# A change to a kernel

A Trainium2 kernel in Tile for eight cores. Each change is traced through the code before it is run; then its result is given, and at the end why.

## The inputs

From the reference program:

~~~python
kernel_name = 'mk_seq_preln_d1_jaxref_r4_0e1c33'
~~~

The reference program's inputs, by name, type and shape, before any split over the cores:

~~~text
L0_attn_x: bfloat16 [4, 2048, 256]
L0_attn_Wq: bfloat16 [256, 256]
L0_attn_Wm: bfloat16 [256, 256]
L0_attn_W1: bfloat16 [256, 512]
L0_attn_W2: bfloat16 [512, 256]
L0_attn_g1: bfloat16 [256]
L0_attn_b1: bfloat16 [256]
L0_attn_g2: bfloat16 [256]
L0_attn_b2: bfloat16 [256]
L0_ffn_sim_matrix: bfloat16 [256, 8]
L0_ffn_gates: bfloat16 [8]
L0_ffn_q_proj: bfloat16 [8, 256, 128]
L0_ffn_k_proj: bfloat16 [8, 256, 128]
L0_ffn_v_proj: bfloat16 [8, 256, 128]
L0_ffn_o_proj: bfloat16 [8, 128, 256]
~~~

## The kernel

This version passes the check below.

~~~python
import numpy as np
import ml_dtypes
import concourse.bass as bass
from concourse import library_config, mybir
from concourse.libnrt import PhysicalAddress, get_dma_mask_from_physical, logical_to_physical_core_id
BF = mybir.dt.bfloat16
F32 = mybir.dt.float32
U32 = mybir.dt.uint32
ET = mybir.EngineType
AF = mybir.ActivationFunctionType
OP = mybir.AluOpType
AX = mybir.AxisListType
LN_EPS = 1e-5
ATTN_EPS = 1e-6
NORM_EPS = 1e-12
def input_shard_spec():
    return {"L0_attn_x": (("core_a", "core_b"), None, None)}
def _phys(node, lg):
    return logical_to_physical_core_id(lg % 128, node, trn_type="TRN2")
def _route(arm, rank):
    node = arm.node_id_4 & 1
    src = _phys(node, arm.logical)
    dst = _phys(node, arm.logical - arm.logical % 8 + rank)
    pa = PhysicalAddress.from_phys(dst)
    return dict(pid=pa.pnc, routing_id=arm.pa.rid, dma_engine_mask=get_dma_mask_from_physical(src, dst))
def _incs_at_zero(arm):
    node = arm.node_id_4 & 1
    base = arm.logical
    return sum(
        bin(get_dma_mask_from_physical(_phys(node, base + q), _phys(node, base))).count("1")
        for q in range(1, 8)
    )
def kernel(tc, ins, outs):
    nc = tc.nc
    out = outs[0]
    V, A, T, G, S = nc.vector, nc.scalar, nc.tensor, nc.gpsimd, nc.sync
    eye = np.eye(128, dtype=np.float32)
    jm = np.full((128, 128), 1.0 / 256, np.float32)
    blk = np.kron(np.eye(4, dtype=np.float32), np.ones((32, 32), np.float32))
    cst_np = np.concatenate([eye, eye - jm, -jm, blk, np.ones((128, 2), np.float32)], 1)
    cst_d = nc.inline_tensor(cst_np.astype(ml_dtypes.bfloat16), name="cst_tab")
    low = np.where(np.tril(np.ones((128, 128))) > 0, 0.0, -1e30)
    dm_np = np.stack([np.concatenate([low, np.full((128, 128), -1e30 if hh == 0 else 0.0)], 1) for hh in range(2)])
    dm_d = nc.inline_tensor(dm_np.astype(ml_dtypes.bfloat16), name="dm_tab")
    NC_ = cst_np.shape[1]
    with (
        tc.sbuf_pool(name="w", bufs=1) as wp,
        tc.sbuf_pool(name="tmp", bufs=2) as tp,
        tc.psum_pool(name="ps", bufs=2) as pp,
    ):
        def psA(dt=F32, shape=(128, 1024)):
            return pp.tile(list(shape), dt, tag="A", bufs=2, name="psA")
        def psB(dt=F32, shape=(128, 512)):
            return pp.tile(list(shape), dt, tag="B", bufs=3, name="psB")
        def psL(dt=F32, shape=(128, 512)):
            return pp.tile(list(shape), dt, tag="L", bufs=1, name="psL")
        xin = ins["L0_attn_x"]
        x = wp.tile([128, 8, 256], BF, name="x", tag="s3")
        hs = S.partition_id() % 2
        xv = xin[0].rearrange("(i h p) c -> p h i c", h=2, p=128)
        for ch in range(2):
            S.dma_start(
                out=x[:, ch * 4:ch * 4 + 4],
                in_=xv[:, bass.ds(hs, 1), ch * 4:ch * 4 + 4].rearrange("p h i c -> p (h i) c"),
            )
        cst = wp.tile([128, NC_], BF, name="cst")
        A.dma_start(out=cst[:], in_=cst_d[:, :])
        wq = wp.tile([128, 2, 256], BF, name="wq")
        A.dma_start(out=wq[:], in_=ins["L0_attn_Wq"].rearrange("(k p) n -> p k n", p=128))
        wm = wp.tile([128, 2, 256], BF, name="wm")
        S.dma_start(out=wm[:], in_=ins["L0_attn_Wm"].rearrange("(k p) n -> p k n", p=128))
        w2 = wp.tile([128, 4, 256], BF, name="w2")
        S.dma_start(out=w2[:], in_=ins["L0_attn_W2"].rearrange("(k p) n -> p k n", p=128))
        rows = wp.tile([128, 4, 256], BF, name="rows")
        for n, nm in enumerate(["g1", "g2", "b1", "b2"]):
            S.dma_start(out=rows[:, n], in_=ins["L0_attn_" + nm][:].partition_broadcast(128))
        w1 = wp.tile([128, 2, 512], BF, name="w1")
        S.dma_start(out=w1[:], in_=ins["L0_attn_W1"].rearrange("(k p) n -> p k n", p=128))
        sim = wp.tile([128, 2, 8], BF, name="sim")
        S.dma_start(out=sim[:], in_=ins["L0_ffn_sim_matrix"].rearrange("(p k) e -> p k e", k=2))
        gts = wp.tile([128, 8], BF, name="gts")
        S.dma_start(out=gts[:], in_=ins["L0_ffn_gates"][:].partition_broadcast(128))
        pw = []
        for nm in ["k_proj", "v_proj", "q_proj"]:
            w = wp.tile([128, 8, 2, 128], BF, name="w" + nm)
            S.dma_start(out=w[:], in_=ins["L0_ffn_" + nm].rearrange("e (p k) d -> p e k d", k=2))
            pw.append(w)
        wk, wv, wqp = pw
        wo = wp.tile([128, 8, 256], BF, name="wo")
        S.dma_start(out=wo[:], in_=ins["L0_ffn_o_proj"].rearrange("e d c -> d e c"))
        dmb = wp.tile([128, 2, 128], BF, name="dmb")
        S.dma_start(out=dmb[:].rearrange("p s c -> p (s c)"), in_=dm_d[bass.ds(hs, 1)].rearrange("h p c -> p (h c)"))
        G.load_library(library_config.all_libraries[10])
        A.preload_act_table_set("natural_log_exp_and_others")
        ident = cst[:, 0:128]
        cdiag = cst[:, 128:256]
        coff = cst[:, 256:384]
        bmask = cst[:, 384:512]
        bmask1 = cst[:, 384:513]
        VO = 512
        CW = 512 + 512
        kvs_r = wp.tile([128, 2, 129], F32, name="kvs_r")
        kvb = wp.tile([128, 2, CW], BF, name="kvb")
        kvr = wp.tile([128, 2, CW], BF, name="kvr")
        recv = wp.tile([128, 8, 8, 256], BF, name="recv")
        eps = wp.tile([128, 2], F32, name="eps")
        V.memset(eps[:, 0:1], LN_EPS)
        V.memset(eps[:, 1:2], ATTN_EPS)
        wdr = [tc.dram_tile([32, 128], BF, name=f"wdr{ch}") for ch in range(2)]
        def rsqrt(o, i, bias=None):
            if bias is None:
                A.activation(out=o, in_=i, func=AF.Ln)
            else:
                A.activation(out=o, in_=i, func=AF.Ln, bias=bias)
            r = A.activation(out=o, in_=o, func=AF.Exp, scale=-0.5)
            return getattr(r, "ins", r)
        with (
            tc.collective(replica_groups=[list(range(8))], shared_outs=[kvs_r[:], kvr[:], recv[:]], sems=11) as cc,
        ):
            wu = wp.tile([128, 512], BF, name="wu")
            V.memset(wu[:], 1.0)
            def warm(o, n):
                for _ in range(n):
                    T.matmul(o, lhsT=wu[:, 0:128], rhs=wu[:, 0:o.shape[-1]], start=True, stop=True, skip_group_check=True)
            mq = psL(F32, (128, 2, 256))
            warm(mq[:].rearrange("p m n -> p (m n)"), 8)
            for m in range(2):
                for k in range(2):
                    T.matmul(mq[:, m], lhsT=cdiag if k == m else coff, rhs=wq[:, k], start=(k == 0), stop=(k == 1))
            wqc = wp.tile([128, 2, 256], BF, name="wqc")
            A.copy(out=wqc[:], in_=mq[:])
            mv0 = wp.tile([128, 8, 2], F32, name="mv0")
            rs0 = wp.tile([128, 8], F32, name="rs0")
            xT = wp.tile([128, 2, 1024], BF, name="xT", tag="s1")
            vq = wp.tile([128, 8, 2, 130], BF, name="vq", tag="s4")
            V.memset(vq[:, :, :, 128:130], 1.0)
            feat = wp.tile([128, 8, 256], BF, name="feat", tag="s2")
            fT = wp.tile([128, 2, 1024], BF, name="fT")
            y = wp.tile([128, 8, 256], F32, name="y")
            ones = wp.tile([128, 128], BF, name="ones")
            G.memset(ones[:], 1.0)
            iot = wp.tile([128, 4, 8], U32, name="iot")
            for e in range(8):
                G.memset(iot[:, :, e], e)
            bsum = wp.tile([128, 256], F32, name="bsum")
            def stats0(ch):
                for it in range(ch * 4, ch * 4 + 4):
                    st = tp.tile([128, 6], F32, name="st", bufs=4)
                    V.bn_stats(out=st[:], in_=x[:, it])
                    V.bn_aggr(out=mv0[:, it], in_=st[:])
            def rstd0(ch):
                cs = slice(ch * 4, ch * 4 + 4)
                rsqrt(rs0[:, cs], mv0[:, cs, 1], eps[:, 0:1])
            def xtr(ch):
                xtp = psB(BF, (128, 2, 512))
                for j in range(4):
                    for k in range(2):
                        T.transpose(xtp[:, k, j * 128:(j + 1) * 128], x[:, ch * 4 + j, k * 128:(k + 1) * 128], ident)
                (A.copy if ch == 0 else V.tensor_copy)(out=xT[:, :, ch * 512:(ch + 1) * 512], in_=xtp[:])
            def qmm(ch):
                qs = []
                for j2 in range(2):
                    qp = psA(F32, (128, 4, 256)) if ch == 1 else (psB if j2 == 0 else psL)(F32, (128, 2, 256))
                    for j in range(2):
                        it = ch * 4 + j2 * 2 + j
                        for k in range(2):
                            T.matmul(qp[:, j], lhsT=xT[:, k, it * 128:(it + 1) * 128], rhs=wqc[:, k], start=(k == 0), stop=(k == 1))
                    qs.append(qp)
                return qs
            exs = [tp.tile([128, 4, 256], BF, name="ex") for _ in range(2)]
            def qexp(ch, qs):
                for j in range(4):
                    A.activation(out=exs[ch][:, j], in_=qs[j // 2][:, j % 2], func=AF.Exp, scale=rs0[:, ch * 4 + j:ch * 4 + j + 1])
            def qval(ch, qs, j, on_act):
                it = ch * 4 + j
                o = vq[:, it, :, 0:128]
                i_ = qs[j // 2][:, j % 2].rearrange("p (g d) -> p g d", g=2)
                if on_act:
                    A.activation(out=o, in_=i_, func=AF.Copy, scale=rs0[:, it:it + 1])
                else:
                    V.tensor_scalar(out=o, in0=i_, scalar1=rs0[:, it:it + 1], scalar2=None, op0=OP.mult)
            def qfeat(ch):
                cs = slice(ch * 4, ch * 4 + 4)
                ex = exs[ch]
                V.tensor_scalar(out=ex[:], in0=ex[:], scalar1=1.0, scalar2=None, op0=OP.min)
                V.scalar_tensor_tensor(
                    out=feat[:, cs].rearrange("p t (g d) -> p t g d", g=2), in0=vq[:, cs, :, 0:128], scalar=1.0,
                    in1=ex[:].rearrange("p t (g d) -> p t g d", g=2), op0=OP.add, op1=OP.max)
            def kvacc(ch):
                for it in range(ch * 4, ch * 4 + 4):
                    for g in range(2):
                        T.matmul(kvp[:, g * 129:(g + 1) * 129], lhsT=feat[:, it, g * 128:(g + 1) * 128], rhs=vq[:, it, g, 0:129],
                                 start=(it == 0 and g == 0), stop=(it == 7), skip_group_check=True)
            def ftr(ch):
                ftp = psB(BF, (128, 2, 512))
                for j in range(4):
                    for g in range(2):
                        T.transpose(ftp[:, g, j * 128:(j + 1) * 128], feat[:, ch * 4 + j, g * 128:(g + 1) * 128], ident)
                return ftp
            def xplus(it):
                G.tensor_tensor(out=y[:, it], in0=x[:, it], in1=bsum[:], op=OP.add)
            def mkbase(it):
                xn = tp.tile([128, 256], F32, name="xn")
                V.tensor_scalar(out=xn[:], in0=x[:, it], scalar1=mv0[:, it, 0:1], scalar2=rs0[:, it:it + 1], op0=OP.subtract, op1=OP.mult)
                G.tensor_tensor(out=y[:, it], in0=xn[:], in1=y[:, it], op=OP.add)
            G.tensor_tensor(out=bsum[:], in0=rows[:, 2], in1=rows[:, 3], op=OP.add)
            for it in range(8):
                xplus(it)
            xtr(0)
            stats0(0)
            xtr(1)
            rstd0(0)
            q0 = qmm(0)
            stats0(1)
            qexp(0, q0)
            rstd0(1)
            q1 = qmm(1)
            for j in range(4):
                qval(0, q0, j, False)
            qexp(1, q1)
            qval(1, q1, 0, False)
            qval(1, q1, 1, False)
            qval(1, q1, 2, True)
            qval(1, q1, 3, True)
            qfeat(0)
            wmT = wp.tile([128, 2, 256], BF, name="wmT")
            wtp = psB(BF, (128, 2, 256))
            for m in range(2):
                for k in range(2):
                    T.transpose(wtp[:, m, k * 128:(k + 1) * 128], wm[:, k, m * 128:(m + 1) * 128], ident)
            A.copy(out=wmT[:], in_=wtp[:])
            kvp = psB()
            warm(kvp[:], 8)
            kvacc(0)
            ftp0 = ftr(0)
            junk = wp.tile([128, 256], BF, name="junk")
            rsum = wp.tile([128, 6], F32, name="rsum")
            wmcg = wp.tile([128, 2, 256], BF, name="wmcg")
            w2cg = wp.tile([128, 4, 256], BF, name="w2cg")
            wsrc = [(wm[:, n], wmcg[:, n]) for n in range(2)] + [(w2[:, n], w2cg[:, n]) for n in range(4)]
            for n in range(1):
                A.activation(out=junk[:], in_=wsrc[n][0], func=AF.Copy, scale=-1.0 / 256, accum_out=rsum[:, n:n + 1])
            A.copy(out=fT[:, :, 0:512], in_=ftp0[:])
            wf = wp.tile([128, 2, 512], BF, name="wf", tag="s5")
            qfeat(1)
            kvacc(1)
            kvs = wp.tile([128, 2, 129], F32, name="kvs")
            V.tensor_tensor(out=kvs[:], in0=kvp[:, 0:258].rearrange("p (g d) -> p g d", g=2), in1=bmask1.unsqueeze(1).to_broadcast([128, 2, 129]), op=OP.mult)
            for arm in tc.SwitchCoreId([ET.Pool], n=256):
                cc.remote_dma(kvs_r[:], kvs[:], remote_sem=cc.sems[0], **_route(arm, (arm.logical % 8) ^ 1))
            ftp1 = ftr(1)
            A.copy(out=fT[:, :, 512:1024], in_=ftp1[:])
            for k in range(2):
                wfp = psB()
                for m in range(2):
                    T.matmul(wfp[:], lhsT=wmT[:, m, k * 128:(k + 1) * 128], rhs=w1[:, m], start=(m == 0), stop=(m == 1))
                A.copy(out=wf[:, k], in_=wfp[:])
            for n in range(1, 6):
                A.activation(out=junk[:], in_=wsrc[n][0], func=AF.Copy, scale=-1.0 / 256, accum_out=rsum[:, n:n + 1])
            sq = wp.tile([128, 2, 8], BF, name="sq")
            V.tensor_tensor(out=sq[:], in0=sim[:], in1=sim[:], op=OP.mult)
            snp = psL()
            for k in range(2):
                T.matmul(snp[:, 0:8], lhsT=ones[:], rhs=sq[:, k], start=(k == 0), stop=(k == 1))
            sg = wp.tile([128, 8], F32, name="sg")
            V.tensor_scalar(out=sg[:], in0=gts[:], scalar1=-80.0, scalar2=None, op0=OP.max)
            for n in range(3):
                V.tensor_scalar(out=wsrc[n][1], in0=wsrc[n][0], scalar1=rsum[:, n:n + 1], scalar2=None, op0=OP.add)
            cc.wait_inc(cc.sems[0], 16, acquire=[kvs_r[:]])
            kvbd = wp.tile([128, 2, 128], BF, name="kvbd")
            ksum = wp.tile([128, 2], F32, name="ksum")
            ksbd = wp.tile([128, 2, 128], BF, name="ksbd")
            V.tensor_tensor(out=ksum[:], in0=kvs[:, :, 128], in1=kvs_r[:, :, 128], op=OP.add)
            for g in range(2):
                V.tensor_scalar(out=ksbd[:, g], in0=bmask, scalar1=ksum[:, g:g + 1], scalar2=None, op0=OP.mult)
            V.tensor_tensor(out=kvbd[:], in0=kvs[:, :, 0:128], in1=kvs_r[:, :, 0:128], op=OP.add)
            for n in range(3, 6):
                V.tensor_scalar(out=wsrc[n][1], in0=wsrc[n][0], scalar1=rsum[:, n:n + 1], scalar2=None, op0=OP.add)
            for it in range(8):
                mkbase(it)
            msgT = [wp.tile([128, 2, 512], BF, name=f"msgT{ch}") for ch in range(2)]
            hT = [wp.tile([128, 4, 512], BF, name=f"hT{ch}", tag=f"s{ch + 1}") for ch in range(2)]
            def linden(ch):
                tk = slice(ch * 512, ch * 512 + 512)
                if ch == 0:
                    dps = [psB()[:] for _ in range(2)]
                else:
                    d2 = psA(F32, (128, 2, 512))
                    dps = [d2[:, g] for g in range(2)]
                for g in range(2):
                    T.matmul(dps[g], lhsT=ksbd[:, g], rhs=fT[:, g, tk], start=True, stop=True)
                dens = []
                for g in range(2):
                    den = tp.tile([128, 512], F32, name="den")
                    A.activation(out=den[:], in_=dps[g], func=AF.Ln, bias=eps[:, 1:2])
                    A.activation(out=den[:], in_=den[:], func=AF.Exp, scale=-1.0)
                    dens.append(den)
                return dens
            def linnum(ch, dens):
                tk = slice(ch * 512, ch * 512 + 512)
                nps = psA(F32, (128, 2, 512))
                if ch == 0:
                    warm(nps[:, 0], 8)
                for g in range(2):
                    T.matmul(nps[:, g], lhsT=kvbd[:, g], rhs=fT[:, g, tk], start=True, stop=True)
                for g in range(2):
                    V.tensor_tensor(out=msgT[ch][:, g], in0=nps[:, g], in1=dens[g][:], op=OP.mult)
            def mlp1(ch, jj):
                hp = psA(F32, (128, 2, 512))
                for j2 in range(2):
                    j4 = jj * 2 + j2
                    for k in range(2):
                        T.matmul(hp[:, j2], lhsT=wf[:, k, j4 * 128:(j4 + 1) * 128], rhs=msgT[ch][:, k], start=(k == 0), stop=(k == 1))
                if jj == 0 or ch == 1:
                    A.activation(out=hT[ch][:, jj * 2:jj * 2 + 2], in_=hp[:], func=AF.Relu)
                else:
                    V.tensor_scalar(out=hT[ch][:, jj * 2:jj * 2 + 2], in0=hp[:], scalar1=0.0, scalar2=None, op0=OP.max)
            ss = wp.tile([128, 2, 8], F32, name="ss")
            rr = wp.tile([128, 2, 8], F32, name="rr")
            mv2 = wp.tile([128, 8, 2], F32, name="mv2")
            rs2 = wp.tile([128, 8], F32, name="rs2")
            def half(i0, n, q, ps, on_act):
                ch = i0 // 4
                pc = ps(F32, (128, n, 256))
                if ch == 0:
                    warm(pc[:].rearrange("p u c -> p (u c)"), 1)
                src, wt, nk = (msgT[ch], wmcg, 2) if q == 0 else (hT[ch], w2cg, 4)
                for u in range(n):
                    j = i0 % 4 + u
                    for k in range(nk):
                        T.matmul(pc[:, u], lhsT=src[:, k, j * 128:(j + 1) * 128], rhs=wt[:, k], start=(k == 0), stop=(k == nk - 1))
                for p in range(0, n, 2):
                    for u in range(p, p + 2):
                        A.activation(out=junk[:], in_=pc[:, u], func=AF.Square, scale=1.0 / 16, accum_out=ss[:, q, i0 + u:i0 + u + 1])
                    last = rsqrt(rr[:, q, i0 + p:i0 + p + 2], ss[:, q, i0 + p:i0 + p + 2], eps[:, 0:1])
                    for u in range(p, p + 2):
                        it = i0 + u
                        tt = tp.tile([128, 256], F32, name="tt", bufs=4)
                        if on_act:
                            A.activation(out=tt[:], in_=pc[:, u], func=AF.Copy, scale=rr[:, q, it:it + 1])
                            G.tensor_tensor(out=tt[:], in0=tt[:], in1=rows[:, q], op=OP.mult)
                        else:
                            V.scalar_tensor_tensor(out=tt[:], in0=pc[:, u], scalar=rr[:, q, it:it + 1], in1=rows[:, q], op0=OP.mult, op1=OP.mult)
                        (G if q == 0 else V).tensor_tensor(out=y[:, it], in0=tt[:], in1=y[:, it], op=OP.add)
                    if q == 1:
                        for u in range(p, p + 2):
                            st = tp.tile([128, 6], F32, name="st", bufs=4)
                            V.bn_stats(out=st[:], in_=y[:, i0 + u])
                            V.bn_aggr(out=mv2[:, i0 + u], in_=st[:])
                return last
            wrt = wp.tile([128, 8, 8], BF, name="wrt")
            qT = wp.tile([128, 1024], BF, name="qT", tag="s5")
            wb = wp.tile([128, 2, 32, 128], BF, name="wb")
            bc = [128, 4, 8]
            zs = [wp.tile([128, 4, 256], BF, name=f"z{ch}") for ch in range(2)]
            zns = [wp.tile([128, 4], F32, name=f"zn{ch}") for ch in range(2)]
            rzs = [wp.tile([128, 4, 8], F32, name=f"rz{ch}") for ch in range(2)]
            zTs = [wp.tile([128, 2, 512], BF, name=f"zT{ch}") for ch in range(2)]
            Ls = [wp.tile([128, 4, 8], F32, name=f"L{ch}") for ch in range(2)]
            m8s = [wp.tile([128, 4, 8], F32, name=f"m8{ch}") for ch in range(2)]
            mfx = wp.tile([128, 2, 4, 8, 32], BF, name="mfx", tag="s3")
            G.memset(mfx[:], 0.0)
            mfs = [mfx[:, ch, :, :, 0] for ch in range(2)]
            def rstd2(i0, n):
                rsqrt(rs2[:, i0:i0 + n], mv2[:, i0:i0 + n, 1], eps[:, 0:1])
            nm2 = wp.tile([128, 8], F32, name="nm2")
            def zmk(it):
                if it < 4:
                    V.tensor_scalar(out=zs[it // 4][:, it % 4], in0=y[:, it], scalar1=mv2[:, it, 0:1], scalar2=rs2[:, it:it + 1], op0=OP.subtract, op1=OP.mult)
                else:
                    V.scalar_tensor_tensor(out=nm2[:, it:it + 1], in0=mv2[:, it, 0:1], scalar=-1.0, in1=rs2[:, it:it + 1], op0=OP.mult, op1=OP.mult)
                    A.activation(out=zs[it // 4][:, it % 4], in_=y[:, it], func=AF.Identity, scale=rs2[:, it:it + 1], bias=nm2[:, it:it + 1])
            def znorm(ch):
                cs = slice(ch * 4, ch * 4 + 4)
                zn = zns[ch]
                V.scalar_tensor_tensor(out=zn[:], in0=mv2[:, cs, 1], scalar=256.0, in1=rs2[:, cs], op0=OP.mult, op1=OP.mult)
                V.tensor_tensor(out=zn[:], in0=zn[:], in1=rs2[:, cs], op=OP.mult)
                V.tensor_scalar(out=zn[:], in0=zn[:], scalar1=NORM_EPS * NORM_EPS, scalar2=None, op0=OP.max)
            def znorm2(ch):
                rsqrt(zns[ch][:], zns[ch][:])
                V.tensor_tensor(out=rzs[ch][:], in0=zns[ch][:].unsqueeze(2).to_broadcast(bc), in1=rn[:].unsqueeze(1).to_broadcast(bc), op=OP.mult)
            psl = {}
            def zpair(pr):
                ch = pr // 2
                if pr % 2 == 0:
                    psl[ch] = psL()
                rstd2(pr * 2, 2)
                ztp = psB(BF, (128, 2, 256))
                warm(ztp[:, 0].bitcast(F32), 4)
                for u in range(2):
                    zmk(pr * 2 + u)
                if pr % 2 == 1:
                    znorm(ch)
                    znorm2(ch)
                for u in range(2):
                    j = (pr % 2) * 2 + u
                    zk = zs[ch][:, j].rearrange("p (c k) -> p k c", k=2)
                    for k in range(2):
                        T.transpose(ztp[:, k, u * 128:(u + 1) * 128], zk[:, k], ident)
                o = (pr % 2) * 256
                A.copy(out=zTs[ch][:, :, o:o + 256], in_=ztp[:])
                for u in range(2):
                    j = (pr % 2) * 2 + u
                    for k in range(2):
                        T.matmul(psl[ch][:, 256 + j * 8:256 + (j + 1) * 8], lhsT=zTs[ch][:, k, j * 128:(j + 1) * 128], rhs=sim[:, k], start=(k == 0), stop=(k == 1))
            def logits(ch):
                lp = psl[ch]
                L, m8 = Ls[ch], m8s[ch]
                key = tp.tile([128, 4, 8], F32, name="key")
                ku = key[:].bitcast(U32)
                vt = tp.tile([128, 4], F32, name="vt")
                def top():
                    for j in range(4):
                        V.max(out=m8[:, j], in_=key[:, j])
                return [
                    lambda: V.tensor_tensor(out=L[:], in0=lp[:, 256:288].rearrange("p (t e) -> p t e", e=8), in1=rzs[ch][:], op=OP.mult),
                    lambda: V.tensor_tensor(out=L[:], in0=L[:], in1=sg[:].unsqueeze(1).to_broadcast(bc), op=OP.subtract),
                    lambda: V.scalar_tensor_tensor(out=ku, in0=L[:].bitcast(U32), scalar=0xFFFFFFF8, in1=iot[:], op0=OP.bitwise_and, op1=OP.bitwise_or),
                    top,
                    lambda: V.scalar_tensor_tensor(out=vt[:], in0=m8[:, :, 0], scalar=0.0, in1=m8[:, :, 2], op0=OP.is_le, op1=OP.mult),
                    lambda: V.tensor_tensor(out=mfs[ch], in0=key[:], in1=vt[:].unsqueeze(2).to_broadcast(bc), op=OP.is_gt),
                ]
            gas = [wp.tile([128, 4, 8], F32, name=f"ga{ch}") for ch in range(2)]
            def weights1(ch):
                gx = tp.tile([128, 4], F32, name="gx")
                V.tensor_scalar(out=gx[:], in0=m8s[ch][:, :, 0], scalar1=0.0, scalar2=None, op0=OP.max)
                V.scalar_tensor_tensor(out=gas[ch][:], in0=Ls[ch][:], scalar=0.0, in1=gx[:].unsqueeze(2).to_broadcast(bc), op0=OP.max, op1=OP.subtract)
                A.activation(out=gas[ch][:], in_=gas[ch][:], func=AF.Exp)
            def weights2(ch):
                ga = gas[ch]
                V.tensor_tensor(out=ga[:], in0=ga[:], in1=mfs[ch], op=OP.mult)
                gs = tp.tile([128, 4], F32, name="gs")
                V.reduce_sum(out=gs[:], in_=ga[:], axis=AX.X)
                V.reciprocal(out=gs[:], in_=gs[:])
                V.tensor_tensor(out=wrt[:, ch * 4:ch * 4 + 4], in0=ga[:], in1=gs[:].unsqueeze(2).to_broadcast(bc), op=OP.mult)
            def weights3(ch):
                wtp_ = psB(BF, (128, 128))
                T.transpose(wtp_[0:32, :], wrt[:, ch * 4:ch * 4 + 4].rearrange("p t e -> p (t e)"), ident)
                wts = tp.tile([32, 128], BF, name="wts")
                V.tensor_copy(out=wts[:], in_=wtp_[0:32, :])
                S.dma_start(out=wdr[ch][:, :], in_=wts[:])
                S.dma_start(out=wb[:, ch].rearrange("p r q -> p (r q)"), in_=wdr[ch][:, :].rearrange("r q -> (r q)").partition_broadcast(128))
            zms = [tp.tile([128, 8, 2, 512], BF, name="zm") for _ in range(2)]
            mr = wp.tile([128, 2, 2, 512], BF, name="mr", tag="s4")
            mrs = [mr[:, ch] for ch in range(2)]
            def maskrows(ch):
                mp = [psB(), psB()]
                for eh in range(2):
                    for j in range(4):
                        T.matmul(mp[eh][:, j * 128:(j + 1) * 128], lhsT=mfx[:, ch, j, eh * 4:eh * 4 + 4].rearrange("p e r -> p (e r)"), rhs=ident, start=True, stop=True)
                for eh in range(2):
                    A.copy(out=mrs[ch][:, eh], in_=mp[eh][:])
            def mask(ch, ep):
                zT, zm = zTs[ch], zms[ch]
                if ep == 0:
                    mp = psB()
                    for j in range(4):
                        T.matmul(mp[:, j * 128:(j + 1) * 128], lhsT=mfx[:, ch, j, 0, 0:1].to_broadcast([128, 128]), rhs=ident, start=True, stop=True)
                    maskrows(ch)
                    V.tensor_tensor(out=zm[:, 0], in0=zT[:], in1=mp[:].unsqueeze(1).to_broadcast([128, 2, 512]), op=OP.mult)
                for e in range(max(1, 2 * ep), 2 * ep + 2):
                    mbs = tp.tile([128, 512], BF, name="mbs", bufs=4)
                    G.partition_broadcast(mbs[:], mrs[ch][32 * (e % 4):32 * (e % 4) + 1, e // 4])
                    V.tensor_tensor(out=zm[:, e], in0=zT[:], in1=mbs[:].unsqueeze(1).to_broadcast([128, 2, 512]), op=OP.mult)
            kvps = {}
            def kv(ch, ep):
                zm = zms[ch]
                if ep == 0:
                    ab_ = psA()
                    kvps[ch] = (ab_[:, 0:512], ab_[:, 512:1024].rearrange("p (j d) -> p j d", j=4), ab_)
                    if ch == 0:
                        for _ in range(4):
                            T.matmul(kvps[ch][0], lhsT=wu[:, 0:128], rhs=zTs[ch][:, 1], start=True, stop=True, skip_group_check=True)
                kp, vp, _ = kvps[ch]
                for e in (2 * ep, 2 * ep + 1):
                    for k in range(2):
                        T.matmul(kp, lhsT=wk[:, e, k], rhs=zm[:, e, k], start=(e == 0 and k == 0), stop=(e == 7 and k == 1))
                        for j in range(4):
                            T.matmul(vp[:, j], lhsT=zm[:, e, k, j * 128:(j + 1) * 128], rhs=wv[:, e, k],
                                     start=(e == 0 and k == 0 and j == 0), stop=(e == 7 and k == 1), skip_group_check=True)
            def kvsend(ch):
                A.copy(out=kvb[:, ch], in_=kvps[ch][2][:])
                for arm in tc.SwitchCoreId([ET.Pool], n=256):
                    cc.remote_dma(kvr[:, ch], kvb[:, ch], remote_sem=cc.sems[1 + ch], **_route(arm, (arm.logical % 8) ^ 1))
            scale = 1.0 / float(np.sqrt(128.0))
            def qproj(ch, t0, t1):
                zm = zms[ch]
                qp2 = psB()
                a_, b_ = t0 * 128, t1 * 128
                for e in range(8):
                    for k in range(2):
                        T.matmul(qp2[:, a_:b_], lhsT=wqp[:, e, k], rhs=zm[:, e, k, a_:b_], start=(e == 0 and k == 0), stop=(e == 7 and k == 1))
                A.activation(out=qT[:, ch * 512 + a_:ch * 512 + b_], in_=qp2[:, a_:b_], func=AF.Copy, scale=scale)
            def run(steps):
                for f in steps:
                    f()
            def weave(a, b, every):
                b = list(b)
                for n, f in enumerate(a):
                    f()
                    if n % every == every - 1 and b:
                        b.pop(0)()
                return b
            A.activation(out=sg[:], in_=sg[:], func=AF.Exp, scale=-1.0)
            V.tensor_scalar(out=sg[:], in0=sg[:], scalar1=1.0, scalar2=None, op0=OP.add)
            V.reciprocal(out=sg[:], in_=sg[:])
            rn = wp.tile([128, 8], F32, name="rn")
            V.tensor_scalar(out=rn[:], in0=snp[:, 0:8], scalar1=NORM_EPS * NORM_EPS, scalar2=None, op0=OP.max)
            rsqrt(rn[:], rn[:])
            d0 = linden(0)
            linnum(0, d0)
            d1 = linden(1)
            mlp1(0, 0)
            linnum(1, d1)
            half(0, 2, 0, psB, False)
            mlp1(0, 1)
            half(2, 2, 0, psB, True)
            half(0, 2, 1, psB, False)
            last = half(2, 2, 1, psB, False)
            zpair(0)
            zpair(1)
            run(logits(0))
            for ep in range(4):
                mask(0, ep)
            with tc.issue_after(last):
                mlp1(1, 0)
                mlp1(1, 1)
                half(4, 4, 0, psA, True)
                half(4, 4, 1, psA, True)
            weights1(0)
            weights2(0)
            weights3(0)
            def vv(src, j):
                o = VO + (j % 4) * 128
                return (kvb if src == 0 else kvr)[:, j // 4, o:o + 128]
            ov = out.rearrange("b (i h p) c -> h p i b c", h=2, p=128)
            state = {}
            def stage_s(i):
                q = qT[:, i * 128:(i + 1) * 128]
                sps, nms = [], []
                if i < 4:
                    n = (i + 1) * 128
                    sp = psB(F32, (128, 2, 256)) if i < 2 else psA(F32, (128, 2, 512))
                    for s_ in range(2):
                        kb = kvb if s_ == 0 else kvr
                        T.matmul(sp[:, s_, 0:n], lhsT=q, rhs=kb[:, 0, 0:n], start=True, stop=False, skip_group_check=True)
                        mm = T.matmul(sp[:, s_, n - 128:n], lhsT=ident, rhs=dmb[:, s_], start=False, stop=True, skip_group_check=True)
                    views = [(sp[:, :, 0:n], lambda P: P[:, :, 0:n], AX.XY)]
                else:
                    n = (i - 3) * 128
                    views = []
                    for s_ in range(2):
                        sp = psA(F32, (128, 2, 512))
                        kb = kvb if s_ == 0 else kvr
                        T.matmul(sp[:, 0], lhsT=q, rhs=kb[:, 0, 0:512], start=True, stop=True)
                        T.matmul(sp[:, 1, 0:n], lhsT=q, rhs=kb[:, 1, 0:n], start=True, stop=False, skip_group_check=True)
                        mm = T.matmul(sp[:, 1, n - 128:n], lhsT=ident, rhs=dmb[:, s_], start=False, stop=True, skip_group_check=True)
                        views.append((sp[:].rearrange("p a b -> p (a b)")[:, 0:512 + n], lambda P: P[:].rearrange("p a b -> p (a b)")[:, 0:512 + n], AX.X))
                nm = tp.tile([128, 2], F32, name="nm", bufs=4)
                for u, (sv, _, ax) in enumerate(views):
                    V.reduce_max(out=nm[:, u:u + 1], in_=sv, axis=ax, negate=True)
                if len(views) == 2:
                    V.tensor_tensor(out=nm[:, 0:1], in0=nm[:, 0:1], in1=nm[:, 1:2], op=OP.min)
                l = tp.tile([128, 2], F32, name="l", bufs=4)
                Ps = []
                for u, (sv, pv, _) in enumerate(views):
                    P = tp.tile([128, 2, 512], BF, name="P", bufs=4)
                    A.activation(out=pv(P), in_=sv, func=AF.Exp, bias=nm[:, 0:1], accum_out=l[:, u:u + 1])
                    Ps.append(P)
                state[i] = dict(P=Ps, l=l, mm=getattr(mm, "ins", mm))
            def stage_t(i):
                Ps = state[i]["P"]
                if i < 4:
                    groups = [[(Ps[0][:, s_, j * 128:(j + 1) * 128], vv(s_, j)) for s_ in range(2) for j in range(i + 1)]]
                else:
                    groups = [[(Ps[s_][:, j // 4, (j % 4) * 128:(j % 4 + 1) * 128], vv(s_, j)) for j in range(i + 1)] for s_ in range(2)]
                pts = []
                for bl in groups:
                    ptp = psB(BF, (128, 8, 128))
                    for n, (pb, _) in enumerate(bl):
                        T.transpose(ptp[:, n], pb, ident)
                    PT = tp.tile([128, 8, 128], BF, name="PT", bufs=3)
                    A.copy(out=PT[:, 0:len(bl)], in_=ptp[:, 0:len(bl)])
                    pts.append(PT)
                po = psL(F32, (128, 128))
                allb = [(pts[g][:, n], vb) for g, bl in enumerate(groups) for n, (_, vb) in enumerate(bl)]
                for n, (pt, vb) in enumerate(allb):
                    T.matmul(po[:], lhsT=vb, rhs=pt, start=(n == 0), stop=(n == len(allb) - 1))
                state[i]["po"] = po
            def stage_f(i):
                st = state[i]
                l = st["l"]
                oT = tp.tile([128, 128], BF, name="oT")
                V.tensor_copy(out=oT[:], in_=st["po"][:])
                os_ = tp.tile([128, 8, 128], BF, name="os_")
                t = i % 4
                V.tensor_tensor(out=os_[:], in0=oT[:].unsqueeze(1).to_broadcast([128, 8, 128]), in1=wb[:, i // 4, t * 8:t * 8 + 8], op=OP.mult)
                rl = tp.tile([128, 1], F32, name="rl")
                if i >= 4:
                    V.tensor_tensor(out=rl[:], in0=l[:, 0:1], in1=l[:, 1:2], op=OP.add)
                    V.reciprocal(out=rl[:], in_=rl[:])
                else:
                    V.reciprocal(out=rl[:], in_=l[:, 0:1])
                fp = psB()
                for e in range(8):
                    T.matmul(fp[:, 0:256], lhsT=os_[:, e], rhs=wo[:, e], start=(e == 0), stop=(e == 7))
                st["fp"], st["rl"] = fp, rl
            def stage_o(i):
                st = state[i]
                V.scalar_tensor_tensor(out=recv[:, 0, i], in0=st["fp"][:, 0:256], scalar=st["rl"][:], in1=y[:, i], op0=OP.mult, op1=OP.add)
            def stage_x(i):
                sem = cc.sems[10 - i]
                for arm in tc.SwitchCoreId([ET.Pool, ET.SP], n=256):
                    r = arm.logical % 8
                    if r != 0:
                        cc.remote_dma(recv[:, r, i], recv[:, 0, i], remote_sem=sem, **_route(arm, 0))
                    else:
                        cc.wait_inc(sem, _incs_at_zero(arm), acquire=[recv[:, 1:, i]])
                        for h_ in range(2):
                            S.dma_start(out=ov[h_][:, i], in_=recv[:, h_::2, i])
            def weights(ch):
                weights1(ch)
                weights2(ch)
                weights3(ch)
            def play(prog, send=True):
                for op in prog.split():
                    i = int(op[1:])
                    if op[0] == "s":
                        stage_s(i)
                        state["mm"] = state[i]["mm"]
                    elif op[0] == "t":
                        stage_t(i)
                    else:
                        with tc.issue_after(state["mm"]):
                            stage_f(i)
                        stage_o(i)
                        stage_x(i)
            zpair(2)
            zpair(3)
            run(logits(1))
            for ep in range(4):
                kv(0, ep)
            kvsend(0)
            qproj(0, 0, 4)
            for ep in range(4):
                mask(1, ep)
            cc.wait_inc(cc.sems[1], 16, acquire=[kvr[:, 0]])
            play("s3")
            kv(1, 0)
            play("s2 t3")
            kv(1, 1)
            kv(1, 2)
            kv(1, 3)
            kvsend(1)
            qproj(1, 3, 4)
            cc.wait_inc(cc.sems[2], 16, acquire=[kvr[:, 1]])
            play("s7")
            weights(1)
            qproj(1, 0, 3)
            play("t2 f3 s6 t7 f2 s5 t6 f7 s1 t5 f6 s4 t1 f5 s0 t4 f1 t0 f4 f0")
~~~

## The check

Each version is built for the chip and then run in the instruction-level simulator with its race detector on. The run must end, and the outputs must be finite and agree with the reference within bounds. A version can fail by a data race, a semaphore race, a deadlock, NaN or inf, wrong values, a read of memory that it has not written, or a refusal by the build. The simulator fills memory that was never written with NaN and refuses most reads of bytes that still belong to an earlier tile. Tile gives a tile its slot at its first write; tiles of one tag take their slots in the order in which the code first writes them, while other ready work may be reordered; a deadlock over slots is found when the kernel is built.

## Change 1, to the kernel above

~~~diff
--- before.py
+++ after.py
@@ -657,4 +657,4 @@
             play("s7")
             weights(1)
             qproj(1, 0, 3)
-            play("t2 f3 s6 t7 f2 s5 t6 f7 s1 t5 f6 s4 t1 f5 s0 t4 f1 t0 f4 f0")
+            play("t2 f3 s1 s6 t7 f2 t1 s0 s5 f1 t6 f7 t0 s4 t5 f6 f0 t4 f5 f4")
~~~

### Trace

1. The diff has one hunk, the last `play(...)` string. The op set stays the same (t2 f3 s6 t7 f2 s5 t6 f7 s1 t5 f6 s4 t1 f5 s0 t4 f1 t0 f4 f0); only the order changes. s1, t1, s0, f1, t0 and f0 move earlier. Touched: PSUM tags A (2 slots), B (3) and L (1); SBUF tags `P`, `nm` and `l` (4), `PT` (3), `oT`, `os_`, `rl` (2); the semaphores `cc.sems[10 - i]`; the `recv` rows. No shape or index changes.

2. Data availability. `play("s3")`, `play("s2 t3")` and `play("s7")` come before. s1 and s0 read `qT` columns 0..255, which `qproj(1, 0, 3)` does not write; `qproj(0, 0, 4)` wrote them. Their `kvb[:, 0]` and `kvr[:, 0]` are covered by the wait on `cc.sems[1]`. s6, s5 and s4 read `qT` columns 512..895, written by `qproj(1, 0, 3)` just before. f1 and f0 use `wb[:, 0]`, loaded by `weights3(0)`. Every t follows its s and every f its t, so no unwritten byte is read.

3. Semaphores. `sem = cc.sems[10 - i]` gives index 10 down to 3 for i = 0..7, one each, apart from sems 0, 1 and 2. All cores run the same order of stage_x: 3, 2, 1, 7, 6, 0, 5, 4. No wait can be met by another row's increments.

4. Tag `l`, 4 slots. First writes run l3, l2, l7, l1, l6, l0, l5, l4. Is a slot held too long? l6 needs l3's slot, whose reader f3 comes before s6. l0 needs l2's, and f2 comes before s0. l5 needs l1's, yet s5 stands before f1. The reader is the V op on `rl` in f1, which needs l1 but no output of s5's exponential. `issue_after` ties f1's TensorE work only to s5's last score matmul, which does not write `l`. So this tag alone allows reordered work and makes no cycle.

5. Tag `P`, 4 slots: P3, P2, P7 (two), then P1, P6 (two), P0, P5 (two), P4 (two). P1 takes P3's slot, released by t3. P6's pair takes P2's and one of P7's; t2 releases the first, t7 the other, although t7 stands after s6. t7 depends on P7 only, so its transposes can run while s6's second exponential is pending, provided its other slots free; see the next step.

6. Tag L, one slot. stage_t ends with `po = psL(F32, (128, 128))`, and the only reader is stage_f's `V.tensor_copy(out=oT[:], in_=st["po"][:])`. Writes follow the t order: t3, t2, t7, t1, t6, t0, t5, t4. Reads follow the f order: f3, f2, f1, f7, f6, f0, f5, f4. First trips: po2 waits for f3's copy, which needs only po3 and the first `oT`; it closes. po7 waits for f2's copy, the second `oT`; it closes.

7. Middle trip, `t7 f2 t1 s0 s5 f1 t6 f7`. po7 holds the sole L slot. po1's first matmul in t1 needs that slot, so it needs the copy into oT7 in f7. Can f7's copy be taken ahead of f1's? The tag `oT` gets first writes in code order: oT3, oT2, oT1, oT7. So oT7 may not take its slot before oT1 does. oT1 is written by f1's copy, which reads po1. Chain: po1 waits on the release of po7, that on oT7's copy, that on oT1's first write, that on po1. The chain closes on itself.

8. Could a second slot break the chain? `psL` has `bufs=1`, and two `oT` slots do not help, because the order within the tag is the blocker, not the count. The earlier order had t sequence 3, 2, 7, 6, 5, 1, 4, 0 and f sequence 3, 2, 7, 6, 5, 1, 4, 0, identical, so each copy freed L for the next t. The new sequences swap 7 and 1 between the lists. Reordering other ready work does not touch any edge of the cycle.

9. Remaining places. Later pairs 6, 0, 5, 4 run in the same order in both lists and would drain. Tag B tiles `ptp` and `fp` are drained by ACT copies and stage_o and add no operand of a new kind. Space is unchanged.

10. Weighing: the accesses keep their data dependencies and Tile orders them, so no race or stale read arises first. The cycle among po7, po1, oT1 and oT7 is present on every schedule that respects tag order, and slot deadlocks appear at build. The forecast is a deadlock found when the kernel is built.

Verdict before the run: it deadlocks (chance of passing: 4 in 100).

### Result

The version deadlocked.

~~~text
concourse.bass_interp.DeadlockException: Deadlock detected!
Tile psL_2713 (needed by I-2714, InstMatmult from kernel.py::588) is waiting for a slot of tag 'L' of pool 'ps' (bufs=1); all of that tag's slots are held by psL_2352.
Tile rl_3515 (needed by I-3516, InstTensorTensor from kernel.py::600) is waiting for a slot of tag 'rl' (without tag= or offset=, a tile's tag is its name) of pool 'tmp' (bufs=2); all of that tag's slots are held by rl_2749, rl_3121.
Tile P_2743 (needed by I-2744, InstActivation from kernel.py::568) is waiting for a slot of tag 'P' (without tag= or offset=, a tile's tag is its name) of pool 'tmp' (bufs=4); all of that tag's slots are held by P_2326, P_2328, P_2726, P_2741.
Tile psA_3467 (needed by I-3468, InstMatmult from kernel.py::555) is waiting for a slot of tag 'A' of pool 'ps' (bufs=2); all of that tag's slots are held by psA_2732, psA_3463.
If the tiles on a line above must be live at the same time, raise bufs= for their tag or give some of them another tag.
Core 0, ins I-2715, InstMatmult from kernel.py::588 deadlocked waiting for instruction I-2714, InstMatmult from kernel.py::588 to start in instruction I-2715
Core 0, ins I-2716, InstMatmult from kernel.py::588 deadlocked waiting for instruction I-2715, InstMatmult from kernel.py::588 to start in instruction I-2716
Core 0, ins I-2746, InstTensorCopy from kernel.py::594 deadlocked waiting for instruction I-2717, InstMatmult from kernel.py::588 to complete in instruction I-2746
Core 0, ins I-2748, InstTensorTensor from kernel.py::597 deadlocked waiting for instruction I-2746, InstTensorCopy from kernel.py::594 to complete in instruction I-2748
Core 0, ins I-2752, InstMatmult from kernel.py::606 deadlocked waiting for instruction I-2748, InstTensorTensor from kernel.py::597 to complete in instruction I-2752
Core 0, ins I-2753, InstMatmult from kernel.py::606 deadlocked waiting for instruction I-2748, InstTensorTensor from kernel.py::597 to complete in instruction I-2753
[cut]
~~~

## Trying a fix

Step 7 found this ring. By matmul count psL_2713 is po1, and psL_2352 is po7; I-2746 is f1's copy. The rl, P and psA lines follow from it; the list is cut. Ordering f7 before f1 matches the t order and keeps chunks 1 and 0 early.

~~~diff
--- before.py
+++ after.py
@@ -658,3 +658,3 @@
             weights(1)
             qproj(1, 0, 3)
-            play("t2 f3 s1 s6 t7 f2 t1 s0 s5 f1 t6 f7 t0 s4 t5 f6 f0 t4 f5 f4")
+            play("t2 f3 s1 s6 t7 f2 t1 s0 s5 f7 t6 f1 t0 s4 t5 f6 f0 t4 f5 f4")
~~~

Both sequences become 3, 2, 7, 1, 6, 0, 5, 4, so each copy into oT frees the slot that the next po needs. The risk is another slot ring: P5's second tile needs t6's transposes, whose B tiles follow fp7 in order. fp7 waits only for s5's score matmul, not its exponentials, so that chain drains. Tags l, PT and rl also drain in a walk with po writes delayed. Passing is likely. Chance of passing: 89 in 100.

The patched version passed the check.

The run confirms that equal t and f orders end the deadlock in the check; the patched version was not run on a chip. The patch cures the fault. It gives up a part of the early move: f1 now follows f7 and t6. The forecast's "waits only for s5's score matmul" is false: fp7 also needs `os_` of f7 and a slot of tag `B`.

## Why change 1 failed

The rule that decides comes from the check's text: tiles of one tag are first written in the order in which the code writes them. It binds `oT` although that tag has two slots, and `psL` gives tag `L` only `bufs=1`. Before the change the t and f stages both ran 3, 2, 7, 6, 5, 1, 4, 0, so each copy out of `L` was also the next first write of `oT`.

On a chip. The build stops while the instructions are being ordered, so no program exists and nothing reaches a chip.

The trace in hindsight. Step 7 decided it, with step 8's comparison of the two orders. One detail of step 2 is false: the wait on `cc.sems[1]` does not cover `kvb[:, 0]`. Such a wait holds later accesses to the buffers in `acquire=`, which names `kvr[:, 0]` alone; `kvb[:, 0]` is written on the same core by the copy in `kvsend(0)`, and Tile orders its readers after that copy. The verdict does not rest on it. Step 5 leaves "provided its other slots free; see the next step" open, since step 6 does not treat `B` and `PT`, from which t7 also takes tiles. The failing run bears out that neither free reordering nor the second `oT` slot breaks the chain, and the patched version, which only swaps the places of f1 and f7, passed.

To carry over. When a software pipeline's stage order is changed, write down the order in which each single-slot tag is filled and the order in which its tiles are read; if the readers write their outputs to tiles of one tag, whose first writes keep code order, the two lists must match.
